# A change to a kernel

A Trainium2 kernel in raw Bass. Each change is traced through the code before it is run; then its result is given, and at the end why.

## The inputs

From the reference program:

~~~python
kernel_name = 'mk_decoder_preln_d1_seqx_r8_9c7a1d'
~~~

The reference program's inputs, by name, type and shape:

~~~text
x: float32 [4, 512, 128]
ctx_768: float32 [4, 32, 96]
L0_attn_W_q: float32 [128, 128]
L0_attn_W_dkv: float32 [128, 32]
L0_attn_W_uk: float32 [32, 128]
L0_attn_W_uv: float32 [32, 128]
L0_attn_W_o: float32 [128, 128]
L0_attn_ln_gamma: float32 [32]
L0_attn_ln_beta: float32 [32]
L0_xattn_Wq: float32 [128, 512]
L0_xattn_Wk: float32 [96, 512]
L0_xattn_Wv: float32 [96, 512]
L0_xattn_Wo: float32 [512, 128]
L0_xattn_bo: float32 [128]
L0_ffn_w_gate: float32 [352, 128]
L0_ffn_w_up: float32 [352, 128]
L0_ffn_w_down: float32 [128, 352]
~~~

## The kernel

This version passes the check below. Parts that the changes do not touch are left out, as marked.

~~~python
import concourse.bass as bass
from concourse import mybir
from contextlib import ExitStack
B, S, DM = 4, 512, 128
P = 128
NT = S // P
H, HD = 16, 8
LAT = 32
NG, GH = 4, 4
XH, XD, XK, CW = 8, 64, 32, 96
XI = XH * XD
FF = 352
BLK = 16
FFB = FF // BLK
WALL = 3 * P + 3 * P + FF
R = 4
RX = R + 1
G2 = 2
EPS = 1e-5
SCALE = float(HD) ** -0.5
XSCALE = float(XD) ** -0.5
ROUND = 1.5 * 2.0 ** 22
BIT_DOWN = 1.0 - 2.0 ** -24
NEG = -1.0e30
SPLIT = 6 * HD
Q_PARTS = [(0, 3), (0, 2), (0, 1)]
K_PARTS = [(0, 0, 0), (1, 1), (2,)]
OFF = [0, 512, 1024, 896]
def decoder_layer(nc, x, ctx_768, L0_attn_W_q, L0_attn_W_dkv, L0_attn_W_uk, L0_attn_W_uv, L0_attn_W_o,
# ... lines 30 to 32 left out
    ALU, ACT, AX = mybir.AluOpType, mybir.ActivationFunctionType, mybir.AxisListType
    parts_dram = nc.dram_tensor("parts_dram", (2, 6, H * HD, S), bf16).ap()
    ctx = ExitStack()
    with ctx:
        def sb(name, shape, dt=f32):
            return ctx.enter_context(nc.sbuf_tensor(name, shape, dt))
        def pb(name, cols=512, dt=f32):
            return ctx.enter_context(nc.psum_tensor(name, [P, cols], dt))
# ... lines 41 to 55 left out
        def early(shape):
            return carve("early", shape)
        def late(shape):
            return carve("late", shape)
        def sem(name):
            return ctx.enter_context(nc.semaphore(name))
        wq_in = sb("wq_in", [P, DM])
        wuk_in = sb("wuk_in", [P, DM])
        wq = sb("wq", [P, DM])
        wqr = sb("wqr", [P, DM])
        wdkv = sb("wdkv", [P, LAT])
        wuk = sb("wuk", [P, DM])
        wukr = sb("wukr", [P, DM])
# ... lines 69 to 71 left out
        beta = sb("beta", [LAT, 1])
        bo = sb("bo", [P, DM])
        cos = sb("cos", [P, S])
        sin = sb("sin", [P, S])
# ... lines 76 to 102 left out
        xn = sb("xn", [P, NT, DM])
        xnT = sb("xnT", [P, S])
        lat = sb("lat", [P, NT, LAT])
# ... lines 106 to 109 left out
        latn = sb("latn", [P, NT, LAT])
        latT = sb("latT", [P, S])
        turned = sb("turned", [P, 2, 2, S])
# ... lines 113 to 117 left out
        nmax = sb("nmax", [P, NT, GH])
# ... lines 119 to 156 left out
        reciph = sb("reciph", [P, R, FFB])
        dqhT = late([P, R, 3 * P])
        outr = sb("outr", [P, NT, DM])
        stp = [pb(f"stp{i}") for i in range(3)]
        mxp = [pb(f"mxp{i}") for i in range(2)]
        pvp = pb("pvp")
        misc = [pb(f"misc{i}") for i in range(2)]
        banks = misc + stp + mxp
        def bank_of(k, side):
            return side if k < LAST else 2 + k % NT
        names = """consts_ready zeros_ready attn_w_loaded ffn_w_loaded xattn_w_loaded
# ... lines 168 to 180 left out
        def wait(eng, name, value):
            if not isinstance(value, int):
                eng.wait_ge(s[name], value)
                eng.nop(nofuse=True)
            elif value > 0:
                eng.wait_ge(s[name], value)
# ... lines 187 to 191 left out
        def in_range(k):
            return 0 <= k < NSLOT
# ... lines 194 to 265 left out
        def _(pool):
# ... lines 267 to 281 left out
            def rstd_of(mv, var, rstd, name, sl, n):
                wait(pool, "mv" + name, n + 1)
                g.tensor_scalar(var[:, sl], mv[:, sl, 1], EPS, None, ALU.add).then_inc(s["var" + name], 1)
                wait(pool, "var" + name, n + 1)
                g.tensor_tensor(rstd[:, sl], var[:, sl], halfneg[:, sl], ALU.pow).then_inc(s["rstd" + name], 1)
            def rope_sum(b, side):
                n = 2 * b + side
                wait(pool, "turned_d", 2 * n + 2)
                g.tensor_tensor(roped[:, side, :], turned[:, side, 0, :], turned[:, side, 1, :], ALU.add)\
                    .then_inc(s["roped_d"], 1)
            def part_rest(b, side):
                n = 2 * b + side
                wait(pool, "high_d", n + 1)
                g.tensor_tensor(rest[:, side, :], roped[:, side, :], parts[:, side, 0, :], ALU.subtract)\
                    .then_inc(s["rest_d"], 1)
            def part_low(b, side):
                n = 2 * b + side
                wait(pool, "mid_d", n + 1)
                g.tensor_tensor(parts[:, side, 2, :], rest[:, side, :], parts[:, side, 1, :], ALU.subtract)\
                    .then_inc(s["low_d"], 1)
# ... lines 302 to 315 left out
            def stage_b(k, u):
                r = k % R
                if u == 4:
                    wait(pool, "xrden_d", k + 1)
                    wait(pool, "xprobT_mm", k - R + 1)
                    g.tensor_tensor(xprob[:, r, :].rearrange("p (h k) -> p h k", k=XK), xexp[:, r, :, :],
                                    spread(xrden[:, r, :], XK), ALU.mult).then_inc(s["xprob_d"], 1)
                if u == 7:
                    rstd_of(mv3, var3, rstd3, "3_d", slice(r, r + 1), k)
                if u == 9:
                    wait(pool, "recipx_d", k + 1)
                    wait(pool, "dqx_d", k - R + 1)
                    g.tensor_tensor(blocks(normx[:, r, :]), blocks(xn3[:, r, :]), spread(recipx[:, r, :], BLK),
                                    ALU.mult).then_inc(s["normx_d"], 1)
            def finish_fp4(norm, expo, scale, dst, sum_name, round_name, dq_name, n):
                wait(pool, sum_name, n + 1)
                g.tensor_tensor(norm, norm, expo, ALU.subtract).then_inc(s[round_name], 1)
                wait(pool, round_name, n + 1)
                g.tensor_tensor(blocks(dst), blocks(norm), spread(scale, BLK), ALU.mult).then_inc(s[dq_name], 1)
            def stage_c(k, u):
# ... lines 336 to 340 left out
                if u == 5:
                    wait(pool, "reciph_d", k + 1)
                    g.tensor_tensor(blocks(tanh[:, r, :]), blocks(hid[:, r, :]), spread(reciph[:, r, :], BLK),
                                    ALU.mult).then_inc(s["normh_d"], 1)
                if u == 7:
                    finish_fp4(tanh[:, r, :], gated[:, r, :], scaleh[:, r, :], hid[:, r, :], "sumh_d", "roundh_d",
                               "dqh_d", k)
            def project(b, g_, u):
                if (g_, u) == (0, 0):
                    rstd_of(mv1, var1, rstd1, "1_d", slice(0, NT), b)
                if (g_, u) == (0, 8):
                    rstd_of(mvl, varl, rstdl, "l_d", slice(0, NT), b)
                if (g_, u) == (1, 5):
                    rope_sum(b, 0)
                if (g_, u) == (1, 7):
                    part_rest(b, 0)
                if (g_, u) == (1, 8):
                    rope_sum(b, 1)
                if (g_, u) == (1, 9):
                    part_low(b, 0)
                if (g_, u) == (2, 0):
                    part_rest(b, 1)
                if (g_, u) == (2, 2):
                    part_low(b, 1)
            def set_up(n, u):
                if (n, u) == (0, 6):
                    pool.wait_ge(s["w_recip"], 1)
                    g.tensor_tensor(blocks(wnorm[:, :]), blocks(wraw[:, :]), spread(wrecip[:, :], BLK), ALU.mult)\
                        .then_inc(s["w_norm"], 1)
                if (n, u) == (1, 2):
                    finish_fp4(wnorm[:, :], wexp[:, :], wscale[:, :], wraw[:, :], "w_sum", "w_round", "w_dq", 0)
            for k in ((0, 0), (0, 8), (1, 5), (1, 7)):
                project(0, *k)
            pool.wait_ge(s["rest_d"], 1)
            g.memset(ks[32:SPLIT + 2, :, :], 1.0).then_inc(s["consts_ready"], 1)
            pool.wait_ge(s["consts_ready"], 3)
            g.memset(va[:, :, :, :], 0.0).then_inc(s["consts_ready"], 1)
            pool.wait_ge(s["consts_ready"], 4)
            g.memset(va[:, :, :, HD:HD + 1], 1.0).then_inc(s["consts_ready"], 1)
            for k in ((1, 9), (1, 8), (2, 0), (2, 2)):
                project(0, *k)
            g.memset(kx[:, :, :, :], 0.0)
            g.memset(vx[:, :, :, :], 0.0).then_inc(s["consts_ready"], 1)
            for n in range(NSLOT + 5):
# ... lines 385 to 399 left out
        def _(act):
            def copy(dst, src, scale=1.0):
                return nc.scalar.activation(dst, src, ACT.Copy, scale=scale)
# ... lines 403 to 411 left out
            def high_part(b, side):
                n = 2 * b + side
                wait(act, "roped_d", n + 1)
                wait(act, "parts_stored" + str(side), 48 * b)
                copy(parts[:, side, 0, :], roped[:, side, :]).then_inc(s["high_d"], 1)
            def mid_part(b, side):
                n = 2 * b + side
                wait(act, "rest_d", n + 1)
                copy(parts[:, side, 1, :], rest[:, side, :]).then_inc(s["mid_d"], 1)
            def project(b, g, u):
                if (g, u) == (0, 4):
                    act.wait_ge(s["xnT_mm"], b + 1)
                    copy(xnT[:, :], misc[1][:, :]).then_inc(s["xnT_d"], 1)
                if (g, u) == (0, 6):
                    act.wait_ge(s["lat_mm"], b + 1)
                    wait(act, "latn_d", b)
                    copy(lat[:, :, :], misc[0][:, 0:NT * LAT].rearrange("p (t l) -> p t l", l=LAT))\
                        .then_inc(s["lat_d"], 1)
                if (g, u) == (1, 1):
                    act.wait_ge(s["latT_mm"], b + 1)
                    wait(act, "v_mm", b)
                    nc.scalar.activation(latT[0:LAT, :], misc[1][0:LAT, :], ACT.Identity, bias=beta[:, :],
                                         scale=gamma[:, :]).then_inc(s["latT_d"], 1)
                if (g, u) == (1, 6):
                    high_part(b, 0)
                if (g, u) == (1, 8):
                    mid_part(b, 0)
                if (g, u) == (1, 9):
                    high_part(b, 1)
                if (g, u) == (2, 1):
                    mid_part(b, 1)
            def values_in(b):
                act.wait_ge(s["v_mm"], b + 1)
                wait(act, "pv_mm", NG * b)
                copy(va[:, :, :, 0:HD], misc[0][:, :].rearrange("p (t h d) -> p t h d", t=NT, d=HD))\
                    .then_inc(s["va_d"], 1)
            def set_up(step):
                m = misc[0]
                act.wait_ge(s["set_mm"], step + 1)
                if step == 0:
                    copy(contextT[:, :], m[0:CW, 0:P]).then_inc(s["set_evac"], 1)
                elif step in (1, 2):
                    src = m[:, :].rearrange("p (c k) -> p c k", c=XI // P)
                    dst = (kx, vx)[step - 1]
                    copy(dst[0:XD, 0, :, :], src[0:XD])
                    copy(dst[XD:P, 1, :, :], src[XD:P]).then_inc(s["set_evac"], 1)
                elif step == 3:
                    copy(xwqT[:, :, :], m[:, :].rearrange("p (c k) -> p c k", c=XI // P)).then_inc(s["set_evac"], 1)
                elif step in (4, 5):
                    for i in range(4):
                        last = copy(wqk[:, :, 4 * (step - 4) + i, :],
                                    m[:, i * P:(i + 1) * P].rearrange("p (b k) -> p b k", k=XK), XSCALE)
                    last.then_inc(s["set_evac"], 1)
                elif step in (6, 7):
                    copy(vwo[:, step - 6, :, :], m[:, :].rearrange("p (b n) -> p b n", b=B)).then_inc(s["set_evac"], 1)
                elif step in (8, 9):
                    copy(wguT[:, step - 8, :], m[:, 0:FF]).then_inc(s["set_evac"], 1)
                else:
                    copy(wdT[:, 0:2, :], m[:, 0:2 * P].rearrange("p (c n) -> p c n", c=2))
                    copy(wdT[0:FF - 2 * P, 2, :], m[0:FF - 2 * P, 2 * P:3 * P]).then_inc(s["set_evac"], 1)
            def exp_unit(n, u):
                act.wait_ge(s["st_mm"], 10 * n + u + 1)
                if u == 0:
                    wait(act, "pv_mm", n - 1)
                pair, k = u // 5, u % 5
                bank = stp[(10 * n + u) % 3]
                if k < 4:
                    at = 512 * (k % 2)
                    dst, src = probs[n % 2][:, 2 * pair + k // 2, at:at + 512], bank[:, :]
                else:
                    dst = probs[n % 2][:, 2 * pair:2 * pair + 2, 1024:1280]
                    src = bank[:, :].rearrange("p (h q) -> p h q", h=2)
                nc.scalar.activation(dst, src, ACT.Exp, scale=SCALE).then_inc(s["probs_d"], 1)
            def max_rows(n):
                act.wait_ge(s["nrows_mm"], n + 1)
                wait(act, "nrows_placed", 16 * n)
                copy(nrows[:, :], misc[1][0:2 * GH, 0:S // 2].bitcast(bf16)).then_inc(s["nrows_d"], 1)
            def values_out(n):
                act.wait_ge(s["pv_mm"], n + 1)
                wait(act, "oTT_mm", n - 1)
                copy(oT[:, n % G2, :], pvp[:, :]).then_inc(s["oT_d"], 1)
# ... lines 493 to 502 left out
            def stage_b(k, u):
                r = k % R
                if u == 2:
                    act.wait_ge(s["xsh_d"], k + 1)
                    wait(act, "xprob_d", k - R + 1)
                    nc.scalar.activation(xexp[:, r, :, :], xsh[:, r, :, :], ACT.Exp).then_inc(s["xexp_d"], 1)
                if u == 5:
                    act.wait_ge(s["xprobT_mm"], k + 1)
                    wait(act, "xo_mm", k - R + 1)
                    copy(xprobT[:, r, :], banks[bank_of(k, 0)][:, 0:2 * P]).then_inc(s["xprobT_d"], 1)
# ... lines 513 to 528 left out
                        .then_inc(s["dqhT_d"], 1)
            act.wait_ge(s["attn_w_loaded"], 16 * 9)
            act.wait_ge(s["consts_ready"], 2)
            for k in ((0, 4), (0, 6), (1, 1), (1, 6), (1, 8)):
                project(0, *k)
            act.wait_ge(s["consts_ready"], 5)
            values_in(0)
            project(0, 1, 9)
            project(0, 2, 1)
            max_rows(0)
            for n in range(NSLOT + 5):
                b, g = n // NG, n % NG
                for u in range(10):
# ... lines 542 to 546 left out
                        stage_b(k, u)
                    if b < B - 1:
                        project(b + 1, g, u)
                    if 0 < b < B and (g, u) == (0, 9):
                        values_in(b)
                    if (n, u) in SET_UP:
                        if SET_UP.index((n, u)) == 1:
                            act.wait_ge(s["consts_ready"], 6)
                        set_up(SET_UP.index((n, u)))
                    if u == 8 and in_range(n + 1):
                        max_rows(n + 1)
                    if u == 8 and in_range(n - 1):
                        values_out(n - 1)
# ... lines 560 to 562 left out
        def _(dve):
            v = nc.vector
            def row_stats(src, stats, mv, name, tiles, n, places=None):
                for t, at in zip(tiles, places or tiles):
                    last = v.bn_stats(stats[:, t, :], src[:, at, :])
                last.then_inc(s["stats" + name], 1)
                wait(dve, "stats" + name, n + 1)
                for t in tiles:
                    last = v.bn_aggr(mv[:, t, :], stats[:, t, :])
                last.then_inc(s["mv" + name], 1)
            def norm_rows(src, dst, mv, rstd, name, tiles, n, done, places=None):
                wait(dve, "rstd" + name, n + 1)
                for t, at in zip(tiles, places or tiles):
                    last = v.tensor_scalar(dst[:, t, :], src[:, at, :], mv[:, t, 0:1], rstd[:, t:t + 1],
                                           ALU.subtract, ALU.mult)
                last.then_inc(s[done], 1)
            def block_scale(src, scale, recip, max_name, scale_name, recip_name, n):
                v.tensor_reduce(scale, blocks(src), axis=AX.X, op=ALU.max, apply_absolute_value=True)\
                    .then_inc(s[max_name], 1)
                wait(dve, max_name, n + 1)
                v.tensor_scalar(scale, scale, 1.0 / 6.0, 1e-12, ALU.mult, ALU.max).then_inc(s[scale_name], 1)
                wait(dve, scale_name, n + 1)
                v.reciprocal(recip, scale).then_inc(s[recip_name], 1)
            def round_fp4(norm, expo, norm_name, exp_name, clamp_name, sum_name, n):
# ... lines 587 to 589 left out
                wait(dve, exp_name, n + 1)
                v.tensor_scalar(expo, expo, 1.0, ROUND, ALU.max, ALU.mult).then_inc(s[clamp_name], 1)
                wait(dve, clamp_name, n + 1)
                v.scalar_tensor_tensor(norm, norm, BIT_DOWN, expo, ALU.mult, ALU.add).then_inc(s[sum_name], 1)
            def turn(b, side, k):
                n = 4 * b + 2 * side + k
                dve.wait_ge(s["rope_mm"], n + 1)
                wait(dve, "low_d", 2 * b + side - 1)
                v.tensor_tensor(turned[:, side, k, :], misc[k][:, :], (cos, sin)[k][:, :], ALU.mult)\
                    .then_inc(s["turned_d"], 1)
            def project(b, g, u):
                if (g, u) == (0, 0):
                    dve.wait_ge(x_loaded[b], 16)
                    row_stats(xin[:, b], stats1, mv1, "1_d", range(NT), b)
                if (g, u) == (0, 2):
                    wait(dve, "xnT_mm", b)
                    norm_rows(xin[:, b], xn, mv1, rstd1, "1_d", range(NT), b, "xn_d")
                if (g, u) == (0, 8):
                    dve.wait_ge(s["lat_d"], b + 1)
                    row_stats(lat, statsl, mvl, "l_d", range(NT), b)
                if (g, u) == (1, 0):
                    wait(dve, "latT_mm", b)
                    norm_rows(lat, latn, mvl, rstdl, "l_d", range(NT), b, "latn_d")
                if g == 1 and u in (3, 4, 6, 7):
                    i = (3, 4, 6, 7).index(u)
                    turn(b, i // 2, i % 2)
            def turned_weights():
                for dst, turn_, src in ((wq, wqr, wq_in), (wuk, wukr, wuk_in)):
                    w = src[:, :].rearrange("p (h d) -> p d h", d=HD)
                    d = turn_[:, :].rearrange("p (d h) -> p d h", d=HD)
                    v.tensor_copy(dst[:, :].rearrange("p (d h) -> p d h", d=HD), w)
                    v.tensor_scalar(d[:, 0:HD // 2, :], w[:, HD // 2:HD, :], -1.0, None, ALU.mult)
                    last = v.tensor_copy(d[:, HD // 2:HD, :], w[:, 0:HD // 2, :])
                last.then_inc(s["w_turned"], 1)
            def set_up(n, u):
                if (n, u) == (0, 5):
                    dve.wait_ge(s["ffn_w_loaded"], 16 * 5)
                    block_scale(wraw[:, :], wscale[:, :], wrecip[:, :], "w_max", "w_scale", "w_recip", 0)
                if (n, u) == (0, 9):
                    round_fp4(wnorm[:, :], wexp[:, :], "w_norm", "w_exp", "w_clamp", "w_sum", 0)
            def max_unit(n, m):
                dve.wait_ge(s["mx_mm"], 12 * n + m + 1)
                if m == 0:
                    wait(dve, "nlow_d", n)
                i, h, k = MAX_UNITS[m]
                w = P * (i + 1)
                v.tensor_reduce(nmax[:, i, h:h + k], mxp[m % 2][:, 0:k * w].rearrange("p (h w) -> p h w", h=k),
                                axis=AX.X, op=ALU.max, negate=True).then_inc(s["nmax_d"], 1)
            def max_parts(n):
                dve.wait_ge(s["nmax_d"], 12 * (n + 1))
                wait(dve, "nrows_mm", n)
                v.tensor_copy(nparts[:, :, 0, :], nmax[:, :, :]).then_inc(s["nhigh_d"], 1)
                dve.wait_ge(s["nhigh_d"], n + 1)
                v.tensor_tensor(nparts[:, :, 1, :], nmax[:, :, :], nparts[:, :, 0, :], ALU.subtract)\
                    .then_inc(s["nlow_d"], 1)
# ... lines 645 to 667 left out
            def stage_b(k, u):
                r = k % R
                if u == 1:
                    dve.wait_ge(s["sim_mm"], k + 1)
                    sim = banks[bank_of(k, 0)][:, 0:XH * XK].rearrange("p (h k) -> p h k", k=XK)
                    v.tensor_reduce(xmax[:, r, :], sim, axis=AX.X, op=ALU.max).then_inc(s["xmax_d"], 1)
                    dve.wait_ge(s["xmax_d"], k + 1)
                    wait(dve, "xexp_d", k - R + 1)
                    v.tensor_tensor(xsh[:, r, :, :], sim, spread(xmax[:, r, :], XK), ALU.subtract)\
                        .then_inc(s["xsh_d"], 1)
                if u == 3:
                    dve.wait_ge(s["xexp_d"], k + 1)
                    v.tensor_reduce(xden[:, r, :], xexp[:, r, :, :], axis=AX.X, op=ALU.add).then_inc(s["xden_d"], 1)
                    dve.wait_ge(s["xden_d"], k + 1)
                    wait(dve, "xprob_d", k - R + 1)
                    v.reciprocal(xrden[:, r, :], xden[:, r, :]).then_inc(s["xrden_d"], 1)
                if u == 7:
                    dve.wait_ge(s["xo_mm"], k + 1)
                    dve.wait_ge(s["x1b_d"], k + 1)
                    wait(dve, "outr_d", k - RX + 1)
                    v.tensor_tensor(x2[:, k % RX, :], banks[bank_of(k, 0)][:, 0:DM], x1b[:, k % RX, :], ALU.add).then_inc(s["x2_d"], 1)
                    dve.wait_ge(s["x2_d"], k + 1)
                    row_stats(x2, stats3, mv3, "3_d", [r], k, [k % RX])
                if u == 9:
                    wait(dve, "normx_d", k - R + 1)
                    norm_rows(x2, xn3, mv3, rstd3, "3_d", [r], k, "xn3_d", [k % RX])
                    wait(dve, "xn3_d", k + 1)
                    wait(dve, "dqx_d", k - R + 1)
                    block_scale(xn3[:, r, :], scalex[:, r, :], recipx[:, r, :], "maxx_d", "scalex_d", "recipx_d", k)
# ... lines 697 to 720 left out
                        dve.wait_ge(stored[k % NT], 16 * (k // NT))
                    v.tensor_tensor(outr[:, k % NT, :], banks[bank_of(k, 1)][:, 0:DM], x2[:, k % RX, :], ALU.add)\
                        .then_inc(s["outr_d"], 1)
            project(0, 0, 0)
            project(0, 0, 2)
            dve.wait_ge(s["attn_w_loaded"], 16 * 9)
            turned_weights()
            for k in ((0, 8), (1, 0), (1, 3), (1, 4), (1, 6), (1, 7)):
                project(0, *k)
            for m in range(12):
                max_unit(0, m)
            max_parts(0)
            for n in range(NSLOT + 5):
                b, g = n // NG, n % NG
                for u in range(10):
                    for k in lot(n - 8):
# ... lines 737 to 746 left out
                        project(b + 1, g, u)
                    if b == 0:
                        set_up(n, u)
                    if in_range(n + 1):
                        for m in MAX_STEPS[u]:
                            max_unit(n + 1, m)
                        if u == 7:
                            max_parts(n + 1)
        @block.tensor
        def _(pe):
            mm, tr = nc.tensor.matmul, nc.tensor.transpose
            reader = [None, None] + 3 * [("probs_d", 10 * NSLOT)] + 2 * [("nmax_d", 12 * NSLOT)]
            def claim(bank, name, count):
                if reader[bank]:
                    wait(pe, *reader[bank])
                reader[bank] = (name, count)
                return banks[bank]
            def project(b, g, u):
                if (g, u) == (0, 4):
                    pe.wait_ge(s["xn_d"], b + 1)
                    m = claim(1, "xnT_d", b + 1)
                    for t in range(NT):
                        last = tr(m[:, t * P:(t + 1) * P], xn[:, t, :], ident[:, :])
                    last.then_inc(s["xnT_mm"], 1)
                if (g, u) == (0, 6):
                    pe.wait_ge(s["xnT_d"], b + 1)
                    m = claim(0, "lat_d", b + 1)
                    for t in range(NT):
                        last = mm(m[:, t * LAT:(t + 1) * LAT], xnT[:, t * P:(t + 1) * P], wdkv[:, :],
                                  start=True, stop=True)
                    last.then_inc(s["lat_mm"], 1)
                if (g, u) == (1, 1):
                    pe.wait_ge(s["latn_d"], b + 1)
                    m = claim(1, "latT_d", b + 1)
                    for t in range(NT):
                        last = tr(m[0:LAT, t * P:(t + 1) * P], latn[:, t, :], ident[:, :])
                    last.then_inc(s["latT_mm"], 1)
                if g == 1 and u in (3, 4, 6, 7):
                    i = (3, 4, 6, 7).index(u)
                    m = claim(i % 2, "turned_d", 4 * b + i + 1)
                    if i == 2:
                        pe.wait_ge(s["latT_d"], b + 1)
                    mm(m[:, :], (wq, wqr, wuk, wukr)[i][:, :], (xnT, latT)[i // 2][:, :], start=True, stop=True)\
                        .then_inc(s["rope_mm"], 1)
            def values_in(b):
                pe.wait_ge(s["latT_d"], b + 1)
                m = claim(0, "va_d", b + 1)
                for t in range(NT):
                    last = mm(m[:, t * P:(t + 1) * P], latT[:, t * P:(t + 1) * P], wuv[:, :], start=True, stop=True)
                last.then_inc(s["v_mm"], 1)
            def set_up(step):
                if step == 0:
                    pe.wait_ge(s["xattn_w_loaded"], 16 * 6)
                if step == 8:
                    pe.wait_ge(s["w_dq"], 1)
                wait(pe, "set_evac", step)
                m = claim(0, "set_evac", step + 1)
                if step == 0:
                    last = tr(m[0:CW, 0:P], context[:, :], ident[:, :])
                elif step in (1, 2):
                    for c in range(XI // P):
                        last = mm(m[:, c * P:(c + 1) * P], (xwk, xwv)[step - 1][:, c * P:(c + 1) * P],
                                  contextT[:, :], start=True, stop=True)
                elif step == 3:
                    for c in range(XI // P):
                        last = tr(m[:, c * P:(c + 1) * P], xwq[:, c * P:(c + 1) * P], ident[:, :])
                elif step in (4, 5):
                    for i in range(4):
                        h = 4 * (step - 4) + i
                        last = mm(m[:, i * P:(i + 1) * P], xwqT[:, h // 2, :], kx[:, h % 2, h // 2, :],
                                  start=True, stop=True)
                elif step in (6, 7):
                    for b in range(B):
                        for i in range(4):
                            h = 4 * (step - 6) + i
                            last = mm(m[32 * i:32 * i + 32, b * P:(b + 1) * P],
                                      vx[:, h % 2, h // 2, b * XK:(b + 1) * XK], xwo[:, h // 2, :],
                                      start=True, stop=True, tile_position=(0, 32 * i))
                elif step in (8, 9):
                    for c in range(3):
                        w = min(P, FF - c * P)
                        at = (3 * (step - 8) + c) * P
                        last = tr(m[:, c * P:c * P + w], wraw[0:w, at:at + P], ident[0:w, 0:w])
                else:
                    for c in range(3):
                        w = min(P, FF - c * P)
                        last = tr(m[0:w, c * P:(c + 1) * P], wraw[:, 6 * P + c * P:6 * P + c * P + w], ident[:, :])
                last.then_inc(s["set_mm"], 1)
            def max_unit(n, m):
                b, g = n // NG, n % NG
                if m == 0 and g in (0, 2):
                    pe.wait_ge(s["k_half" + str(g // 2)], 16 * (b + 1))
                    pe.wait_ge(s["q_half" + str(g // 2)], 16 * (b + 1))
                wait(pe, "nmax_d", 12 * n + m - 1)
                i, h0, k = MAX_UNITS[m]
                w = P * (i + 1)
                for h in range(h0, h0 + k):
                    bank = mxp[m % 2][:, (h - h0) * w:(h - h0 + 1) * w]
                    hh = GH * g + h
                    mm(bank, qs[0:SPLIT, hh, i * P:(i + 1) * P], ks[0:SPLIT, hh, 0:w], start=True, stop=False)
                    last = mm(bank[:, i * P:w], identb[:, :], causal[:, :], start=False, stop=True)
                last.then_inc(s["mx_mm"], 1)
            def max_rows(n):
                pe.wait_ge(s["nlow_d"], n + 1)
                m = claim(1, "nrows_d", n + 1)[0:2 * GH, 0:S // 2].bitcast(bf16)
                for t in range(NT):
                    last = tr(m[:, t * P:(t + 1) * P], nparts[:, t, :, :].rearrange("p a h -> p (a h)"),
                              identb[:, :])
                last.then_inc(s["nrows_mm"], 1)
            def score_unit(n, u):
                if u == 0:
                    pe.wait_ge(s["nrows_placed"], 16 * (n + 1))
                wait(pe, "probs_d", 10 * n + u - 2)
                bank = stp[(10 * n + u) % 3]
                pair, k = u // 5, u % 5
                h0 = GH * (n % NG) + 2 * pair
                if k < 4:
                    work = [(h0 + k // 2, j, OFF[j] % 512) for j in ((0,), (1, 3))[k % 2]]
                else:
                    work = [(h0, 2, 0), (h0 + 1, 2, 256)]
                for h, j, at in work:
                    last = mm(bank[:, at:at + S - P * j], ks[:, h, j * P:(j + 1) * P], qs[:, h, j * P:S],
                              start=True, stop=True)
                last.then_inc(s["st_mm"], 1)
            def values(n, j):
                if j == 0:
                    pe.wait_ge(s["masked_d"], 2 * (n + 1))
                    pe.wait_ge(s["va_d"], n // NG + 1)
                    wait(pe, "oT_d", n)
                for i in range(GH):
                    last = mm(pvp[32 * i:32 * i + 32, j * P:S], va[:, j, GH * (n % NG) + i, :],
                              probs[n % 2][:, i, OFF[j]:OFF[j] + S - P * j], start=(j == 0), stop=(j == NT - 1),
                              tile_position=(0, 32 * i))
                if j == NT - 1:
                    last.then_inc(s["pv_mm"], 1)
            def values_turned(n):
                pe.wait_ge(s["oT_d"], n + 1)
                m = claim(0, "att_d", n + 1)
                for t in range(NT):
# ... lines 886 to 902 left out
            def stage_b(k, u):
                r, b = k % R, k // NT
                if u == 1:
                    pe.wait_ge(s["xn2T_d"], k + 1)
                    m = claim(bank_of(k, 0), "xsh_d", k + 1)
                    mm(m[:, 0:XH * XK], xn2T[:, r, :], wqk[:, b, :, :].rearrange("p h k -> p (h k)"),
                       start=True, stop=True).then_inc(s["sim_mm"], 1)
                if u == 5:
                    pe.wait_ge(s["xprob_d"], k + 1)
                    m = claim(bank_of(k, 0), "xprobT_d", k + 1)
                    for c in range(2):
                        last = tr(m[:, c * P:(c + 1) * P], xprob[:, r, c * P:(c + 1) * P], ident[:, :])
                    last.then_inc(s["xprobT_mm"], 1)
                if u == 7:
                    pe.wait_ge(s["xprobT_d"], k + 1)
                    m = claim(bank_of(k, 0), "x2_d", k + 1)
                    for c in range(2):
                        last = mm(m[:, 0:DM], xprobT[:, r, c * P:(c + 1) * P], vwo[:, c, b, :],
                                  start=(c == 0), stop=(c == 1))
                    last.then_inc(s["xo_mm"], 1)
# ... lines 923 to 949 left out
                                  start=(c == 0), stop=(c == 2))
                    last.then_inc(s["down_mm"], 1)
            pe.wait_ge(s["consts_ready"], 2)
            project(0, 0, 4)
            pe.wait_ge(s["attn_w_loaded"], 16 * 9)
            project(0, 0, 6)
            pe.wait_ge(s["w_turned"], 1)
            for k in ((1, 3), (1, 4), (1, 1), (1, 6), (1, 7)):
                project(0, *k)
            values_in(0)
            for m in range(12):
                max_unit(0, m)
            max_rows(0)
            for n in range(NSLOT + 5):
                b, g = n // NG, n % NG
                for u in range(10):
                    if in_range(n):
# ... lines 967 to 976 left out
                        stage_b(k, u)
                    if b < B - 1:
                        project(b + 1, g, u)
                    if 0 < b < B and (g, u) == (0, 9):
                        values_in(b)
                    if (n, u) in SET_UP:
                        set_up(SET_UP.index((n, u)))
                    if in_range(n + 1):
                        for m in MAX_STEPS[u]:
                            max_unit(n + 1, m)
                        if u == 8:
                            max_rows(n + 1)
                    if in_range(n - 1) and u in (1, 3, 5, 7):
                        values(n - 1, u // 2)
NSLOT = B * NG
LAST = (B - 1) * NT
SPACE = 2 * RX * P + R * (9 * P + 4 * XH * XK + 3 * FF + 3 * P)
MAX_STEPS = [(0, 1), (2,), (3, 4), (5,), (6, 7), (8,), (9, 10), (11,), (), ()]
SET_UP = [(0, 0), (0, 1), (0, 2), (0, 5), (0, 7), (0, 8), (1, 0), (1, 1), (2, 0), (2, 2), (2, 5)]
MAX_UNITS = [(3, 0, 1), (3, 1, 1), (3, 2, 1), (3, 3, 1), (2, 0, 1), (2, 1, 1), (2, 2, 1), (2, 3, 1),
             (1, 0, 2), (1, 2, 2), (0, 0, 2), (0, 2, 2)]
_INS = ['x', 'ctx_768', 'L0_attn_W_q', 'L0_attn_W_dkv', 'L0_attn_W_uk', 'L0_attn_W_uv', 'L0_attn_W_o',
# ... lines 999 to 1007 left out
def kernel(**inputs):
# ... lines 1009 to 1014 left out
    cos, sin = rope_tables()
    for name, a in [(n, inputs[n]) for n in _INS] + [("rope_cos", cos), ("rope_sin", sin)]:
        a = _np.ascontiguousarray(a)
        arrays[f"in_{name}"] = a
        args[name] = nc.dram_tensor(f"in_{name}", a.shape, _mybir.dt.from_np(a.dtype), kind="ExternalInput").ap()
    args["out0"] = nc.dram_tensor("out_0", (B, S, DM), _mybir.dt.float32, kind="ExternalOutput").ap()
# ... lines 1021 to 1024 left out
~~~

## The check

Each version is built for the chip and then run in the instruction-level simulator with its race detector on. The run must end, and the outputs must be finite and agree with the reference within bounds. A version can fail by a data race, a semaphore race, a deadlock, NaN or inf, wrong values, a read of memory that it has not written, or a refusal by the build. The simulator fills memory that was never written with NaN and refuses most reads of bytes that still belong to an earlier tile.

## Change 1, to the kernel above

~~~diff
--- before.py
+++ after.py
@@ -157,11 +157,11 @@
         reciph = sb("reciph", [P, R, FFB])
         dqhT = late([P, R, 3 * P])
         outr = sb("outr", [P, NT, DM])
-        stp = [pb(f"stp{i}") for i in range(3)]
-        mxp = [pb(f"mxp{i}") for i in range(2)]
+        stp = [pb(f"stp{i}") for i in range(2)]
+        mxp = [pb(f"mxp{i}") for i in range(3)]
         pvp = pb("pvp")
         misc = [pb(f"misc{i}") for i in range(2)]
-        banks = misc + stp + mxp
+        banks = misc + stp + mxp + [pvp]
         def bank_of(k, side):
             return side if k < LAST else 2 + k % NT
         names = """consts_ready zeros_ready attn_w_loaded ffn_w_loaded xattn_w_loaded
@@ -346,21 +346,21 @@
                     finish_fp4(tanh[:, r, :], gated[:, r, :], scaleh[:, r, :], hid[:, r, :], "sumh_d", "roundh_d",
                                "dqh_d", k)
             def project(b, g_, u):
-                if (g_, u) == (0, 0):
+                if (g_, u) == WHEN["rstd"]:
                     rstd_of(mv1, var1, rstd1, "1_d", slice(0, NT), b)
-                if (g_, u) == (0, 8):
+                if (g_, u) == WHEN["lat_rstd"]:
                     rstd_of(mvl, varl, rstdl, "l_d", slice(0, NT), b)
-                if (g_, u) == (1, 5):
+                if (g_, u) == WHEN["sum0"]:
                     rope_sum(b, 0)
-                if (g_, u) == (1, 7):
+                if (g_, u) == WHEN["rest0"]:
                     part_rest(b, 0)
-                if (g_, u) == (1, 8):
+                if (g_, u) == WHEN["sum1"]:
                     rope_sum(b, 1)
-                if (g_, u) == (1, 9):
+                if (g_, u) == WHEN["low0"]:
                     part_low(b, 0)
-                if (g_, u) == (2, 0):
+                if (g_, u) == WHEN["rest1"]:
                     part_rest(b, 1)
-                if (g_, u) == (2, 2):
+                if (g_, u) == WHEN["low1"]:
                     part_low(b, 1)
             def set_up(n, u):
                 if (n, u) == (0, 6):
@@ -369,16 +369,16 @@
                         .then_inc(s["w_norm"], 1)
                 if (n, u) == (1, 2):
                     finish_fp4(wnorm[:, :], wexp[:, :], wscale[:, :], wraw[:, :], "w_sum", "w_round", "w_dq", 0)
-            for k in ((0, 0), (0, 8), (1, 5), (1, 7)):
-                project(0, *k)
+            for name in ("rstd", "lat_rstd", "sum0", "rest0"):
+                project(0, *WHEN[name])
             pool.wait_ge(s["rest_d"], 1)
             g.memset(ks[32:SPLIT + 2, :, :], 1.0).then_inc(s["consts_ready"], 1)
             pool.wait_ge(s["consts_ready"], 3)
             g.memset(va[:, :, :, :], 0.0).then_inc(s["consts_ready"], 1)
             pool.wait_ge(s["consts_ready"], 4)
             g.memset(va[:, :, :, HD:HD + 1], 1.0).then_inc(s["consts_ready"], 1)
-            for k in ((1, 9), (1, 8), (2, 0), (2, 2)):
-                project(0, *k)
+            for name in ("low0", "sum1", "rest1", "low1"):
+                project(0, *WHEN[name])
             g.memset(kx[:, :, :, :], 0.0)
             g.memset(vx[:, :, :, :], 0.0).then_inc(s["consts_ready"], 1)
             for n in range(NSLOT + 5):
@@ -419,26 +419,26 @@
                 wait(act, "rest_d", n + 1)
                 copy(parts[:, side, 1, :], rest[:, side, :]).then_inc(s["mid_d"], 1)
             def project(b, g, u):
-                if (g, u) == (0, 4):
+                if (g, u) == WHEN["xnT"]:
                     act.wait_ge(s["xnT_mm"], b + 1)
-                    copy(xnT[:, :], misc[1][:, :]).then_inc(s["xnT_d"], 1)
-                if (g, u) == (0, 6):
+                    copy(xnT[:, :], misc[0][:, :]).then_inc(s["xnT_d"], 1)
+                if (g, u) == WHEN["lat"]:
                     act.wait_ge(s["lat_mm"], b + 1)
                     wait(act, "latn_d", b)
                     copy(lat[:, :, :], misc[0][:, 0:NT * LAT].rearrange("p (t l) -> p t l", l=LAT))\
                         .then_inc(s["lat_d"], 1)
-                if (g, u) == (1, 1):
+                if (g, u) == WHEN["latT"]:
                     act.wait_ge(s["latT_mm"], b + 1)
                     wait(act, "v_mm", b)
-                    nc.scalar.activation(latT[0:LAT, :], misc[1][0:LAT, :], ACT.Identity, bias=beta[:, :],
+                    nc.scalar.activation(latT[0:LAT, :], misc[0][0:LAT, :], ACT.Identity, bias=beta[:, :],
                                          scale=gamma[:, :]).then_inc(s["latT_d"], 1)
-                if (g, u) == (1, 6):
+                if (g, u) == WHEN["high0"]:
                     high_part(b, 0)
-                if (g, u) == (1, 8):
+                if (g, u) == WHEN["mid0"]:
                     mid_part(b, 0)
-                if (g, u) == (1, 9):
+                if (g, u) == WHEN["high1"]:
                     high_part(b, 1)
-                if (g, u) == (2, 1):
+                if (g, u) == WHEN["mid1"]:
                     mid_part(b, 1)
             def values_in(b):
                 act.wait_ge(s["v_mm"], b + 1)
@@ -474,7 +474,7 @@
                 if u == 0:
                     wait(act, "pv_mm", n - 1)
                 pair, k = u // 5, u % 5
-                bank = stp[(10 * n + u) % 3]
+                bank = stp[u % 2]
                 if k < 4:
                     at = 512 * (k % 2)
                     dst, src = probs[n % 2][:, 2 * pair + k // 2, at:at + 512], bank[:, :]
@@ -529,12 +529,12 @@
                         .then_inc(s["dqhT_d"], 1)
             act.wait_ge(s["attn_w_loaded"], 16 * 9)
             act.wait_ge(s["consts_ready"], 2)
-            for k in ((0, 4), (0, 6), (1, 1), (1, 6), (1, 8)):
-                project(0, *k)
+            for name in ("xnT", "lat", "latT", "high0", "mid0"):
+                project(0, *WHEN[name])
             act.wait_ge(s["consts_ready"], 5)
             values_in(0)
-            project(0, 1, 9)
-            project(0, 2, 1)
+            project(0, *WHEN["high1"])
+            project(0, *WHEN["mid1"])
             max_rows(0)
             for n in range(NSLOT + 5):
                 b, g = n // NG, n % NG
@@ -547,13 +547,13 @@
                         stage_b(k, u)
                     if b < B - 1:
                         project(b + 1, g, u)
-                    if 0 < b < B and (g, u) == (0, 9):
+                    if 0 < b < B and (g, u) == (0, VALUES_IN):
                         values_in(b)
                     if (n, u) in SET_UP:
                         if SET_UP.index((n, u)) == 1:
                             act.wait_ge(s["consts_ready"], 6)
                         set_up(SET_UP.index((n, u)))
-                    if u == 8 and in_range(n + 1):
+                    if u == MAX_ROWS and in_range(n + 1):
                         max_rows(n + 1)
                     if u == 8 and in_range(n - 1):
                         values_out(n - 1)
@@ -591,28 +591,27 @@
                 v.tensor_scalar(expo, expo, 1.0, ROUND, ALU.max, ALU.mult).then_inc(s[clamp_name], 1)
                 wait(dve, clamp_name, n + 1)
                 v.scalar_tensor_tensor(norm, norm, BIT_DOWN, expo, ALU.mult, ALU.add).then_inc(s[sum_name], 1)
-            def turn(b, side, k):
-                n = 4 * b + 2 * side + k
-                dve.wait_ge(s["rope_mm"], n + 1)
+            def turn(b, i, side, k, bank):
+                dve.wait_ge(s["rope_mm"], 4 * b + i + 1)
                 wait(dve, "low_d", 2 * b + side - 1)
-                v.tensor_tensor(turned[:, side, k, :], misc[k][:, :], (cos, sin)[k][:, :], ALU.mult)\
+                v.tensor_tensor(turned[:, side, k, :], banks[bank][:, :], (cos, sin)[k][:, :], ALU.mult)\
                     .then_inc(s["turned_d"], 1)
             def project(b, g, u):
-                if (g, u) == (0, 0):
+                if (g, u) == WHEN["stats"]:
                     dve.wait_ge(x_loaded[b], 16)
                     row_stats(xin[:, b], stats1, mv1, "1_d", range(NT), b)
-                if (g, u) == (0, 2):
+                if (g, u) == WHEN["xn"]:
                     wait(dve, "xnT_mm", b)
                     norm_rows(xin[:, b], xn, mv1, rstd1, "1_d", range(NT), b, "xn_d")
-                if (g, u) == (0, 8):
+                if (g, u) == WHEN["lat_stats"]:
                     dve.wait_ge(s["lat_d"], b + 1)
                     row_stats(lat, statsl, mvl, "l_d", range(NT), b)
-                if (g, u) == (1, 0):
+                if (g, u) == WHEN["latn"]:
                     wait(dve, "latT_mm", b)
                     norm_rows(lat, latn, mvl, rstdl, "l_d", range(NT), b, "latn_d")
-                if g == 1 and u in (3, 4, 6, 7):
-                    i = (3, 4, 6, 7).index(u)
-                    turn(b, i // 2, i % 2)
+                for i, (when, side, k, bank) in enumerate(ROTARY):
+                    if (g, u) == when:
+                        turn(b, i, side, k, bank)
             def turned_weights():
                 for dst, turn_, src in ((wq, wqr, wq_in), (wuk, wukr, wuk_in)):
                     w = src[:, :].rearrange("p (h d) -> p d h", d=HD)
@@ -633,7 +632,7 @@
                     wait(dve, "nlow_d", n)
                 i, h, k = MAX_UNITS[m]
                 w = P * (i + 1)
-                v.tensor_reduce(nmax[:, i, h:h + k], mxp[m % 2][:, 0:k * w].rearrange("p (h w) -> p h w", h=k),
+                v.tensor_reduce(nmax[:, i, h:h + k], mxp[m % 3][:, 0:k * w].rearrange("p (h w) -> p h w", h=k),
                                 axis=AX.X, op=ALU.max, negate=True).then_inc(s["nmax_d"], 1)
             def max_parts(n):
                 dve.wait_ge(s["nmax_d"], 12 * (n + 1))
@@ -721,15 +720,17 @@
                         dve.wait_ge(stored[k % NT], 16 * (k // NT))
                     v.tensor_tensor(outr[:, k % NT, :], banks[bank_of(k, 1)][:, 0:DM], x2[:, k % RX, :], ALU.add)\
                         .then_inc(s["outr_d"], 1)
-            project(0, 0, 0)
-            project(0, 0, 2)
+            project(0, *WHEN["stats"])
+            project(0, *WHEN["xn"])
             dve.wait_ge(s["attn_w_loaded"], 16 * 9)
             turned_weights()
-            for k in ((0, 8), (1, 0), (1, 3), (1, 4), (1, 6), (1, 7)):
-                project(0, *k)
+            for when in (WHEN["lat_stats"], WHEN["latn"], *(rotary[0] for rotary in ROTARY)):
+                project(0, *when)
             for m in range(12):
                 max_unit(0, m)
             max_parts(0)
+            for m in range(3):
+                max_unit(1, m)
             for n in range(NSLOT + 5):
                 b, g = n // NG, n % NG
                 for u in range(10):
@@ -747,47 +748,47 @@
                         project(b + 1, g, u)
                     if b == 0:
                         set_up(n, u)
-                    if in_range(n + 1):
-                        for m in MAX_STEPS[u]:
-                            max_unit(n + 1, m)
-                        if u == 7:
-                            max_parts(n + 1)
+                    for ahead, m in MAX_STEPS[u]:
+                        if in_range(n + 1 + ahead):
+                            max_unit(n + 1 + ahead, m)
+                    if u == MAX_PARTS and in_range(n + 1):
+                        max_parts(n + 1)
         @block.tensor
         def _(pe):
             mm, tr = nc.tensor.matmul, nc.tensor.transpose
-            reader = [None, None] + 3 * [("probs_d", 10 * NSLOT)] + 2 * [("nmax_d", 12 * NSLOT)]
+            reader = [None, None] + 2 * [("probs_d", 10 * NSLOT)] + 3 * [("nmax_d", 12 * NSLOT)] + [None]
             def claim(bank, name, count):
                 if reader[bank]:
                     wait(pe, *reader[bank])
                 reader[bank] = (name, count)
                 return banks[bank]
             def project(b, g, u):
-                if (g, u) == (0, 4):
+                if (g, u) == WHEN["xnT"]:
                     pe.wait_ge(s["xn_d"], b + 1)
-                    m = claim(1, "xnT_d", b + 1)
+                    m = claim(0, "xnT_d", b + 1)
                     for t in range(NT):
                         last = tr(m[:, t * P:(t + 1) * P], xn[:, t, :], ident[:, :])
                     last.then_inc(s["xnT_mm"], 1)
-                if (g, u) == (0, 6):
+                if (g, u) == WHEN["lat"]:
                     pe.wait_ge(s["xnT_d"], b + 1)
                     m = claim(0, "lat_d", b + 1)
                     for t in range(NT):
                         last = mm(m[:, t * LAT:(t + 1) * LAT], xnT[:, t * P:(t + 1) * P], wdkv[:, :],
                                   start=True, stop=True)
                     last.then_inc(s["lat_mm"], 1)
-                if (g, u) == (1, 1):
+                if (g, u) == WHEN["latT"]:
                     pe.wait_ge(s["latn_d"], b + 1)
-                    m = claim(1, "latT_d", b + 1)
+                    m = claim(0, "latT_d", b + 1)
                     for t in range(NT):
                         last = tr(m[0:LAT, t * P:(t + 1) * P], latn[:, t, :], ident[:, :])
                     last.then_inc(s["latT_mm"], 1)
-                if g == 1 and u in (3, 4, 6, 7):
-                    i = (3, 4, 6, 7).index(u)
-                    m = claim(i % 2, "turned_d", 4 * b + i + 1)
-                    if i == 2:
-                        pe.wait_ge(s["latT_d"], b + 1)
-                    mm(m[:, :], (wq, wqr, wuk, wukr)[i][:, :], (xnT, latT)[i // 2][:, :], start=True, stop=True)\
-                        .then_inc(s["rope_mm"], 1)
+                for i, (when, side, k, bank) in enumerate(ROTARY):
+                    if (g, u) == when:
+                        m = claim(bank, "turned_d", 4 * b + i + 1)
+                        if side == 1:
+                            pe.wait_ge(s["latT_d"], b + 1)
+                        mm(m[:, :], ((wq, wqr), (wuk, wukr))[side][k][:, :], (xnT, latT)[side][:, :],
+                           start=True, stop=True).then_inc(s["rope_mm"], 1)
             def values_in(b):
                 pe.wait_ge(s["latT_d"], b + 1)
                 m = claim(0, "va_d", b + 1)
@@ -837,11 +838,11 @@
                 if m == 0 and g in (0, 2):
                     pe.wait_ge(s["k_half" + str(g // 2)], 16 * (b + 1))
                     pe.wait_ge(s["q_half" + str(g // 2)], 16 * (b + 1))
-                wait(pe, "nmax_d", 12 * n + m - 1)
+                wait(pe, "nmax_d", 12 * n + m - 2)
                 i, h0, k = MAX_UNITS[m]
                 w = P * (i + 1)
                 for h in range(h0, h0 + k):
-                    bank = mxp[m % 2][:, (h - h0) * w:(h - h0 + 1) * w]
+                    bank = mxp[m % 3][:, (h - h0) * w:(h - h0 + 1) * w]
                     hh = GH * g + h
                     mm(bank, qs[0:SPLIT, hh, i * P:(i + 1) * P], ks[0:SPLIT, hh, 0:w], start=True, stop=False)
                     last = mm(bank[:, i * P:w], identb[:, :], causal[:, :], start=False, stop=True)
@@ -856,8 +857,8 @@
             def score_unit(n, u):
                 if u == 0:
                     pe.wait_ge(s["nrows_placed"], 16 * (n + 1))
-                wait(pe, "probs_d", 10 * n + u - 2)
-                bank = stp[(10 * n + u) % 3]
+                wait(pe, "probs_d", 10 * n + u - 1)
+                bank = stp[u % 2]
                 pair, k = u // 5, u % 5
                 h0 = GH * (n % NG) + 2 * pair
                 if k < 4:
@@ -872,7 +873,7 @@
                 if j == 0:
                     pe.wait_ge(s["masked_d"], 2 * (n + 1))
                     pe.wait_ge(s["va_d"], n // NG + 1)
-                    wait(pe, "oT_d", n)
+                    claim(PV_BANK, "oT_d", n + 1)
                 for i in range(GH):
                     last = mm(pvp[32 * i:32 * i + 32, j * P:S], va[:, j, GH * (n % NG) + i, :],
                               probs[n % 2][:, i, OFF[j]:OFF[j] + S - P * j], start=(j == 0), stop=(j == NT - 1),
@@ -950,16 +951,18 @@
                                   start=(c == 0), stop=(c == 2))
                     last.then_inc(s["down_mm"], 1)
             pe.wait_ge(s["consts_ready"], 2)
-            project(0, 0, 4)
+            project(0, *WHEN["xnT"])
             pe.wait_ge(s["attn_w_loaded"], 16 * 9)
-            project(0, 0, 6)
+            project(0, *WHEN["lat"])
             pe.wait_ge(s["w_turned"], 1)
-            for k in ((1, 3), (1, 4), (1, 1), (1, 6), (1, 7)):
-                project(0, *k)
+            for when in (ROTARY[0][0], ROTARY[1][0], WHEN["latT"], ROTARY[2][0], ROTARY[3][0]):
+                project(0, *when)
             values_in(0)
             for m in range(12):
                 max_unit(0, m)
             max_rows(0)
+            for m in range(3):
+                max_unit(1, m)
             for n in range(NSLOT + 5):
                 b, g = n // NG, n % NG
                 for u in range(10):
@@ -977,22 +980,31 @@
                         stage_b(k, u)
                     if b < B - 1:
                         project(b + 1, g, u)
-                    if 0 < b < B and (g, u) == (0, 9):
+                    if 0 < b < B and (g, u) == (0, VALUES_IN):
                         values_in(b)
                     if (n, u) in SET_UP:
                         set_up(SET_UP.index((n, u)))
-                    if in_range(n + 1):
-                        for m in MAX_STEPS[u]:
-                            max_unit(n + 1, m)
-                        if u == 8:
-                            max_rows(n + 1)
+                    for ahead, m in MAX_STEPS[u]:
+                        if in_range(n + 1 + ahead):
+                            max_unit(n + 1 + ahead, m)
+                    if u == MAX_ROWS and in_range(n + 1):
+                        max_rows(n + 1)
                     if in_range(n - 1) and u in (1, 3, 5, 7):
                         values(n - 1, u // 2)
 NSLOT = B * NG
 LAST = (B - 1) * NT
 SPACE = 2 * RX * P + R * (9 * P + 4 * XH * XK + 3 * FF + 3 * P)
-MAX_STEPS = [(0, 1), (2,), (3, 4), (5,), (6, 7), (8,), (9, 10), (11,), (), ()]
-SET_UP = [(0, 0), (0, 1), (0, 2), (0, 5), (0, 7), (0, 8), (1, 0), (1, 1), (2, 0), (2, 2), (2, 5)]
+MAX_STEPS = [((0, 3), (0, 4)), ((0, 5),), ((0, 6),), ((0, 7), (0, 8)), ((0, 9),), ((0, 10), (0, 11)), (), (),
+             ((1, 0), (1, 1)), ((1, 2),)]
+MAX_PARTS, MAX_ROWS = 6, 7
+WHEN = {"stats": (0, 0), "rstd": (0, 0), "xn": (0, 2), "xnT": (0, 3), "lat": (0, 6), "lat_stats": (0, 7),
+        "lat_rstd": (0, 8), "latn": (0, 9), "latT": (1, 3),
+        "sum0": (1, 0), "high0": (1, 1), "rest0": (1, 2), "mid0": (1, 4), "low0": (1, 5),
+        "sum1": (1, 9), "high1": (2, 0), "rest1": (2, 1), "mid1": (2, 2), "low1": (2, 3)}
+PV_BANK = 7
+ROTARY = [((0, 8), 0, 1, 1), ((0, 9), 0, 0, PV_BANK), ((1, 6), 1, 0, 0), ((1, 8), 1, 1, 1)]
+VALUES_IN = 8
+SET_UP = [(0, 1), (0, 4), (0, 8), (1, 1), (1, 4), (1, 8), (2, 3), (2, 6), (3, 3), (3, 6), (3, 8)]
 MAX_UNITS = [(3, 0, 1), (3, 1, 1), (3, 2, 1), (3, 3, 1), (2, 0, 1), (2, 1, 1), (2, 2, 1), (2, 3, 1),
              (1, 0, 2), (1, 2, 2), (0, 0, 2), (0, 2, 2)]
 _INS = ['x', 'ctx_768', 'L0_attn_W_q', 'L0_attn_W_dkv', 'L0_attn_W_uk', 'L0_attn_W_uv', 'L0_attn_W_o',
~~~

### Trace

1. The diff in order.
- `stp` falls to 2 banks and `mxp` rises to 3. `banks` gains `pvp`, so 0,1 = misc, 2,3 = stp, 4,5,6 = mxp, 7 = pvp.
- Pool `project`: its steps are named through `WHEN`, and its prologue calls go by name.
- Act `project`: the same; `xnT` and `latT` are now read from `misc[0]`. `exp_unit` uses `stp[u % 2]`. `values_in` and `max_rows` move to `VALUES_IN` and `MAX_ROWS`.
- DVE: `turn(b, i, side, k, bank)`; `project` uses `WHEN` and loops over `ROTARY`; `mxp[m % 3]`; the prologue list is rewritten; three `max_unit(1, m)` are added; `MAX_STEPS` carries `ahead`.
- PE: `reader` matches the new banks; `project`, `max_unit` (wait `m - 2`), `score_unit` (wait `u - 1`), `values` (claim of bank 7) and the prologue change.
- Constants: `MAX_STEPS`, `MAX_PARTS`, `MAX_ROWS`, `WHEN`, `PV_BANK`, `ROTARY`, `VALUES_IN`, `SET_UP`.

2. PSUM space and bank indices. 2 + 3 + 1 + 2 = 8 tensors of [128, 512] fp32, one 2 KiB bank each, which are the eight banks of the Trainium skill's PSUM page. `reader` has 2+2+3+1 = 8 entries. For k >= 12, `bank_of` gives 2..5 = stp0, stp1, mxp0, mxp1, whose initial readers are `probs_d` 160 twice and `nmax_d` 192 twice. That fits the new owners.

3. `score_unit`, two banks. Unit 10n+u uses `stp[u % 2]`; 10n is even, so units alternate across slots. Unit q overwrites the bank of q-2, and `probs_d >= q-1` means units 0..q-2 have been read. At q = 0 and 1 the waits are for -1 and 0, so they are skipped on fresh banks. At n = 15, u = 9 the wait is 158 of 160. Closed by `wait(pe, "probs_d", 10 * n + u - 1)`.

4. `max_unit`, three banks. 12 is a multiple of 3, so unit q reuses the bank of q-3, and `nmax_d >= q-2` covers it. Units run in order: 0..11 of slot 0 and 0..2 of slot 1 in the prologue; then 3..11 of slot n+1 at u = 0..5, and 0..2 of slot n+2 at u = 8, 9. At n = 0 that is slot 1 from 3 to 11, then slot 2 from 0. DVE `max_parts(n+1)` at u = 6 precedes slot n+2's m = 0, so `nmax` is read before it is overwritten, with `wait(dve, "nlow_d", n)` behind it. Its own wait for `nmax_d` 12(n+2) follows m = 11 at u = 5. Consistent on both engines.

5. Bank 7 in the steady loop. `project(b+1, 0, 9)` claims bank 7 with `turned_d` 4(b+1)+2, after the previous reader `oT_d` (at b = 0, the prologue's `turned_d` 2); `values` at the next slot's u = 1 claims it back. `values(n-1, 3)` at u = 7 comes before u = 9, so no group is interrupted. That handover depends on `turned_d` being an exact count of turns, which the prologue must establish.

6. Keys per engine: can one (g, u) select two actions, given that the prologue calls `project` by key?
- Pool: (0,0), (0,8), (1,0), (1,2), (1,5), (1,9), (2,1), (2,3), all distinct.
- Act: (0,3), (0,6), (1,1), (1,3), (1,4), (2,0), (2,2), all distinct.
- PE: (0,3), (0,6), (0,8), (0,9), (1,3), (1,6), (1,8), all distinct.
- DVE: `"latn": (0, 9)` and `ROTARY[1]` = `((0, 9), 0, 0, PV_BANK)` share a key.
In the main loop one call at (0,9) does both once, which is harmless. The prologue needs its own trace.

7. DVE prologue by hand: `for when in (WHEN["lat_stats"], WHEN["latn"], *(rotary[0] for rotary in ROTARY))` gives (0,7), (0,9), (0,8), (0,9), (1,6), (1,8).
- (0,7): lat statistics.
- (0,9): `norm_rows` writes `latn`, `latn_d` = 1; then `turn(0, 1, 0, 0, 7)` waits `rope_mm >= 2` and writes `turned[:,0,0]`, `turned_d` = 1.
- (0,8): turn i=0 reads bank 1 and writes `turned[:,0,1]`, `turned_d` = 2.
- (0,9) again: `norm_rows` writes `latn` a second time, `latn_d` = 2; turn i=1 runs again, `turned_d` = 3.
- (1,6): `turned_d` = 4. (1,8): `turned_d` = 5.
Four turns were meant, and five happen.

8. Does anything hold the second `latn` write back from PE's reads of it? PE order: rotary 0, rotary 1, then `latT`: `pe.wait_ge(s["latn_d"], b + 1)` with value 1, met by the first write. Its four transposes then read `latn`. On DVE the only guard before the rewrite is `wait(dve, "latT_mm", b)` with b = 0, which `wait` skips because the value is not positive, and `rstdl_d >= 1`, already met. The intervening turns wait `rope_mm` 2 and 1, both incremented before the transposes are issued. So nothing orders the second write against the transposes: a race on `latn`.

9. Is `turned` safe? Pool `rope_sum(0, 0)` waits `turned_d >= 2`, reached after turn i=0, and reads `turned[:,0,0]`. The second turn i=1 rewrites those bytes; its guard `low_d` has value -1 and is skipped. A second unordered pair.

10. The shifted counts in PSUM. PE rotary 3 claims bank 1 behind `turned_d >= 1`, but count 1 now comes from turn i=1 on bank 7; turn i=0, which reads bank 1, makes count 2. The other PE wait, `latT_d`, comes from the `latn` path, not from turn i=0. `values_in(0)` claims bank 0 behind `turned_d >= 3`, which the repeated turn meets before turn i=2 has read bank 0. PE writing while DVE reads one bank is the collision in the Trainium skill's PSUM page, which hardware neither arbitrates nor stalls.

11. Could it hang before these? The first (0,9) needs `rope_mm` 2, which needs `xnT_d` and `w_turned`; `turned_weights()` precedes it on DVE, and banks 1 and 7 start with reader `None`. `rstdl_d` comes from Pool after `lat_stats`. Surplus counts only let waits pass early, so no cycle forms here. The increments come from one queue, so the semaphores themselves are not contested.

12. Remaining places. `xnT`, `lat` and `latT` on bank 0 agree between PE and Act and are claimed in turn. In batch 1, `latn_d >= 2` is already met by the surplus, so that wait no longer covers batch 1's `latn` write; that is a later consequence. `lot`, `stage_a` and `stage_d` are left out and do not alter the prologue.

13. Weighing. The repeated key (0,9) happens on every schedule, in the prologue, and leaves `latn`, `turned` and bank 1 accessed with no ordering. Wrong values from shifted counts could follow, but the detector should meet the unordered accesses first. The forecast is a data race, with `latn` or a rotary bank as the first report.

Verdict before the run: it fails with a data race (chance of passing: 3 in 100).

### Result

The version failed with a data race.

~~~text
RaceCondition: Single-core race (core 0)
WRITE(latn) without proper synchronization with prior op WRITE(latn) which is DVE instruction #27, but this WRITE is only synchronized with DVE instructions through #26.
Prior Instruction I-1836 : DVE TensorScalarPtr wait:S[rstdl_d]>=1 out=[dt.float32@latn_set:[[128, 128], [1, 32]]] in=[dt.float32@lat_set:[[128, 128], [1, 32]], dt.float32@mvl_set:[[8, 128], [1, 1]], dt.float32@rstdl_set:[[4, 128], [1, 1]]] op0=AluOpType.subtract reverse0=False op1=AluOpType.mult reverse1=False apply_transpose=False is_tensor_scalar_addr=False is_scalar_tensor_tensor=False is_tensor_tensor_scan=False negate_second_output=False 
Current Instruction I-1845 : DVE TensorScalarPtr wait:S[rstdl_d]>=1 out=[dt.float32@latn_set:[[128, 128], [1, 32]]] in=[dt.float32@lat_set:[[128, 128], [1, 32]], dt.float32@mvl_set:[[8, 128], [1, 1]], dt.float32@rstdl_set:[[4, 128], [1, 1]]] op0=AluOpType.subtract reverse0=False op1=AluOpType.mult reverse1=False apply_transpose=False is_tensor_scalar_addr=False is_scalar_tensor_tensor=False is_tensor_tensor_scan=False negate_second_output=False 
~~~

## Trying a fix

Step 7 of the trace already found this fault, with step 8: the message's WRITE(latn) pair, I-1836 as DVE instruction #27 and then I-1845, is `norm_rows` run twice by the DVE prologue's repeated key (0, 9). The prologue must visit that key once, after (0, 8).

~~~diff
--- before.py
+++ after.py
@@ -725,5 +725,5 @@
             dve.wait_ge(s["attn_w_loaded"], 16 * 9)
             turned_weights()
-            for when in (WHEN["lat_stats"], WHEN["latn"], *(rotary[0] for rotary in ROTARY)):
+            for when in (WHEN["lat_stats"], *(rotary[0] for rotary in ROTARY)):
                 project(0, *when)
             for m in range(12):
~~~

The DVE prologue becomes (0,7), (0,8), (0,9), (1,6), (1,8): one `latn` write and four turns, in the order of `ROTARY`. Counts 1 to 4 of `turned_d` then match the claims on banks 1, 7, 0 and 1. `latn` now follows turn 0, but PE issues rotary 0 and 1 before it waits for `latn_d`, so no cycle forms. The risk is a fault of the new steady schedule against left-out DMA or stage lines. Chance of passing: 85 in 100.

The patched version passed the check.

The pass confirms that the prologue needs only one visit to (0, 9), made after (0, 8); the patched version was not run on a chip. The patch cures the fault and takes back no part of the change. In the prologue the `latn` write now follows turn i=0. The shared key stays in the tables, where the main loop visits it once per batch; a separate DVE key for `latn` in `WHEN` is another place to mend.

## Why change 1 failed

`project` acts on whatever matches its key, so a prologue may pass each (g, u) only once. That follows from the `if` lines of `project`. Before the change the DVE prologue listed keys that were all distinct.

Storing the same `latn` values again would alone probably do no damage. The surplus counts would: `values_in(0)` may write bank 0 while turn i=2 still reads it. The Trainium skill's PSUM page says that such a collision raises an error and may return wrong data. Harm on a chip is thus likely (not run).

The trace in hindsight. The forecast of a data race was right. Step 7 decided it, with the key clash found in step 6. Recounted: the failing prologue makes five turns for four; rotary 3 waits `turned_d` 1, `values_in(0)` waits 3; the score wait at the last unit is 158; the banks and `reader` entries number eight. Step 8 paired the second `latn` write with PE's transposes; the message paired it with the first DVE write, a pair the trace did not name, though the cause is the same. The patched version has neither the `turned` rewrite of step 9 nor the shifted counts of step 10, since its prologue runs turn i=0 before turn i=1 and each of them once. Its pass also settles, for the simulator, the bank rotation of steps 3 to 5 and the hidden stages that step 12 left open.

To carry over. When step constants move into tables such as `WHEN` and `ROTARY` and a prologue calls a dispatcher once per entry, check on each engine that no two entries share a key, or that the prologue visits a shared key once and in order. A shared key is harmless in a loop that visits it once, but a prologue that calls it once per entry repeats both actions and adds surplus semaphore counts.
